# A change to a kernel

A Trainium2 kernel in raw Bass. Each change is traced through the code before it is run; then its result is given, and at the end why.

## The inputs

From the reference program:

~~~python
kernel_name = 'mk_xattn_ffn_d2_seqx_r4_cd0e2e'
~~~

The reference program's inputs, by name, type and shape:

~~~text
x: float32 [16, 256, 256]
itok_S_0_31: int32 [256]
ctx_1024: float32 [16, 256, 256]
mask_1x1xSxS2_fk1: float32 [1, 1, 256, 256]
L0_ffn_w_red: float32 [256, 16]
L0_ffn_wg: float32 [8, 16]
L0_ffn_W1: float32 [8, 256, 512]
L0_ffn_b1: float32 [8, 512]
L0_ffn_W2: float32 [8, 512, 256]
L0_ffn_b2: float32 [8, 256]
L1_xattn_Wq: float32 [256, 256]
L1_xattn_bq: float32 [256]
L1_xattn_Wk: float32 [256, 256]
L1_xattn_bk: float32 [256]
L1_xattn_Wv: float32 [256, 256]
L1_xattn_bv: float32 [256]
L1_xattn_Wo: float32 [256, 256]
L1_xattn_bo: float32 [256]
L1_ffn_gate_w: float32 [1024, 256]
L1_ffn_up_w: float32 [1024, 256]
L1_ffn_down_w: float32 [256, 1024]
L1_ffn_s_in: float32 [1]
L1_ffn_s_in_down: float32 [1]
~~~

## The kernel

This version passes the check below. Parts that the changes do not touch are left out, as marked.

~~~python
from contextlib import ExitStack
import numpy as np
import concourse.bass as bass
from concourse import mybir
ALU = mybir.AluOpType
ACT = mybir.ActivationFunctionType
AX = mybir.AxisListType
F32 = mybir.dt.float32
BF16 = mybir.dt.bfloat16
I32 = mybir.dt.int32
I16 = mybir.dt.int16
U32 = mybir.dt.uint32
P = 128
EPS = 1e-5
# ... lines 15 to 18 left out
class Steps:
    def __init__(self, eng, sem):
        self.eng, self.sem, self.n, self.i, self.per, self.start = eng, sem, 0, None, 0, 0
    def enter(self, i, per):
        self.i, self.per, self.start = i, per, self.n
    def leave(self, times):
        assert self.n - self.start == self.per, (self.n - self.start, self.per)
        self.n = self.start + self.per * times
        self.i = None
    def put(self, ins):
        ins.then_inc(self.sem, 1)
        self.n += 1
        return self.n
    def need(self, n=None):
        n = self.n if n is None else n
        self.eng.wait_ge(self.sem, n if self.i is None else self.i * self.per + n)
# ... lines 35 to 41 stand in the diff
    DC = D // P
    E1 = NB
    E2 = W1.shape[1]
    H2 = W1.shape[3]
    HC2 = H2 // P
    NTILE = NT // P
    GR = wgT.shape[0]
    JS = P // NB
    JU = JS // 2
    PU = P // 2
    NCH = -(-((S + E1 * (JU - 1)) // JU) // 2)
    NCH = -(-NCH // 8) * 8
    NG = NCH // 4
    NIX = NCH + 8
    ROWW = D + E2 + 4
    C_LG, C_MR, C_ID = D, D + E2, D + E2 + 2
    R2 = NT + P
# ... lines 59 to 62 left out
    HD = D // NH
# ... lines 64 to 70 left out
    XB = NB + 1
    rows_d = nc.dram_tensor("rows_by_expert", (E2 * R2 + P, ROWW), F32).ap()
    x2_d = nc.dram_tensor("x_after_ffn", (NT, D), F32).ap()
    es = ExitStack()
    with es:
        def sb(name, shape, dt=F32, stack=es):
            return stack.enter_context(nc.sbuf_tensor(name, shape, dt))
        def sem(name):
# ... lines 79 to 85 stand in the diff
        before = sb("before", [P, P])
        iota_c = sb("iota_c", [P, P])
        iota_r = sb("iota_r", [P, 1])
        iota_ri = sb("iota_ri", [P, 1], I32)
        onesb = sb("onesb", [P, P], BF16)
        beforeb = sb("beforeb", [P, P], BF16)
        jslot = sb("jslot", [P, JS, NB])
        region = sb("region", [P, E2])
# ... lines 94 to 100 stand in the diff
        WoS = sb("WoS", [P, DC, D])
        bqS = sb("bqS", [P, DC])
# ... lines 103 to 112 left out
        ea = ExitStack()
        W1s = sb("W1s", [P, E2, DC, H2], F32, ea)
# ... lines 115 to 123 left out
        chkb = sb("chkb", [E1, P], F32, ea)
# ... lines 125 to 129 left out
        sp1 = sb("sp1", [P, 2], F32, ea)
        lmat = sb("lmat", [P, 2, P], F32, ea)
        rmat = sb("rmat", [P, 2, NIX], F32, ea)
        pm16i = sb("pm16i", [P, 1], I32, ea)
        pmS = sb("pmS", [P, 1], F32, ea)
        valid = sb("valid", [P, NIX], F32, ea)
        inv = sb("inv", [P, NIX], F32, ea)
        idxf = sb("idxf", [P, NIX], F32, ea)
        idxu = sb("idxu", [P, NIX], U32, ea)
        nid1 = sb("nid1", [P, NIX], F32, ea)
        ecmp = W2s[0:1, E2 - 2:E2].rearrange("p e c d -> p (e c d)")[:, 0:2 * NIX * E1].rearrange("p (n e) -> p n e", e=E1)
        ecf = sb("ecf", [1, 2 * NIX], F32, ea)
        eci = sb("eci", [1, 2 * NIX], I32, ea)
        wredT_s = sb("wredT_s", [GR, D], F32, ea)
# ... lines 144 to 158 stand in the diff
        amf = sb("amf", [P, 4], F32, ea)
        oh = sb("oh", [P, 4, E2], F32, ea)
# ... lines 161 to 167 stand in the diff
        bcmp = sb("bcmp", [1, 2, NSX, E2], F32, ea)
        bt = sb("bt", [1, 4, NSX], F32, ea)
# ... lines 170 to 177 stand in the diff
        num = sb("num", [P, 4, E2], F32, ea)
# ... lines 179 to 203 left out
        cb = sb("cb", [P, DC, S], F32, eg)
# ... lines 205 to 236 left out
        ec.close()
# ... lines 238 to 254 stand in the diff
        s_cb, s_cxn, s_ct, s_cxt, s_ck, s_cke, s_cq, s_cqe, s_cv, s_cve = [
            sem(n) for n in ("s_cb", "s_cxn", "s_ct", "s_cxt", "s_ck", "s_cke", "s_cq", "s_cqe", "s_cv", "s_cve")]
        s_S, s_sub, s_exp, s_pT, s_pTe, s_pv, s_cn, s_cT, s_cTe, s_wo, s_fin = [
            sem(n) for n in ("s_S", "s_sub", "s_exp", "s_pT", "s_pTe", "s_pv", "s_cn", "s_cT", "s_cTe", "s_wo", "s_fin")]
        s_add = sem("s_add")
        s_cdone = sem("s_cdone")
        s_ctx, s_bnd, s_bndA, s_flag, s_vg, s_vn = [sem(n) for n in ("s_ctx", "s_bnd", "s_bndA", "s_flag", "s_vg", "s_vn")]
        n_cb, n_xn, n_ct, n_xt, n_kv, n_kb, n_q, n_qe = [sem(n) for n in ("n_cb", "n_xn", "n_ct", "n_xt", "n_kv", "n_kb", "n_q", "n_qe")]
        n_S, n_add, n_sub, n_exp, n_pT, n_pTe, n_pv = [sem(n) for n in ("n_S", "n_add", "n_sub", "n_exp", "n_pT", "n_pTe", "n_pv")]
        n_cn, n_cT, n_cTe, n_wo, n_fin = [sem(n) for n in ("n_cn", "n_cT", "n_cTe", "n_wo", "n_fin")]
# ... lines 265 to 268 left out
        s_h, s_ue, s_gs, s_hu = sem("s_h"), sem("s_ue"), sem("s_gs"), sem("s_hu")
        s_out = sem2("s_out")
        N_CONST = 12
        block = es.enter_context(nc.Block())
        @block.sync
        def _(sp):
            def load_expert(e):
                sp.dma_start(W1s[:, bass.ds(e, 1)], W1[:, bass.ds(e, 1)]).then_inc(s_w, 16)
                sp.dma_start(W2s[:, bass.ds(e, 1)], W2[:, bass.ds(e, 1)]).then_inc(s_w, 16)
            sp.dma_start(itoki[:], itok).then_inc(s_itok, 16)
# ... lines 279 to 289 stand in the diff
            sp.dma_start(WkS[:], WkT).then_inc(s_cw, 16)
# ... lines 291 to 293 left out
            sp.dma_start(bkS[:], bk).then_inc(s_cw, 16)
# ... lines 295 to 316 stand in the diff
                    r = sp.value_load(b_row[0:1, bass.ds(g * 4 + u, 1)], min_val=0, max_val=E2 * R2)
                    sp.dma_start(row[h][:, u, :], rows_d[bass.ds(r, P), :]).then_inc(s_ld[h], 16)
# ... lines 319 to 336 left out
            with sp.Fori(0, NTILE // 4) as i:
                for k in range(2):
                    sp.wait_ge(s_y, i * 4 + (2 * k + 2))
                    sp.dma_start(out[bass.ds(i * 4 * P + 2 * k * P, 2 * P), :].rearrange("(t p) d -> p t d", p=P),
                                 yo[:, k]).then_inc(s_out[k], 16)
            for k in range(2):
                sp.wait_ge(s_out[k], 16 * (NTILE // 4) + 16)
# ... lines 344 to 407 stand in the diff
                        pool.wait_ge(s_x2, i * 8 + (h * 4 + u + 1))
                        pool.sem_inc(s_idle, 1)
                        pool.indirect_dma_start(x2_d, bass.IndirectOffsetOnAxis(ap=niU[:, h, u:u + 1], axis=0),
                                                row[h][:, u, 0:D], None, bounds_check=NT - 1,
                                                oob_is_err=False).then_inc(s_sc2[h], 16)
            pool.wait_ge(s_bnd, 1)
            pool.partition_all_reduce(boundA[:], bound[:], P, bass.bass_isa.ReduceOp.max).then_inc(s_bndA, 1)
# ... lines 415 to 421 left out
            with pool.If(narrow == 1):
# ... lines 423 to 425 left out
                def context(bt, h):
                    pool.tensor_copy(nCB[h][:], ctxs[:, bass.ds(bt, 1), :, S - KW:S].rearrange("p o c s -> p (o c) s")
                                     .unsqueeze(2).broadcast_to([P, DC, 2, KW])).then_inc(n_cb, 1)
# ... lines 429 to 433 left out
                pool.wait_ge(n_kv, NB + 2)
            with pool.Else():
# ... lines 436 to 442 stand in the diff
            pool.drain().then_inc(s_cdone, 1)
# ... lines 444 to 456 left out
        @block.scalar
# ... lines 458 to 489 stand in the diff
                act.dma_start(rows_d[bass.ds(r, P), :], zeros[:]).then_inc(s_zd, 16)
            act.activation(tscr[:], tscr[:], ACT.Gelu)
            def scores_rows(g, h):
                act.wait_ge(s_dl, g + 1)
                act.activation(th[:], dl[:], ACT.Tanh, scale=0.5).then_inc(s_th, 1)
                for p in range(2):
                    act.wait_ge(s_tb, g * 2 + (p + 1))
                    act.copy(xt[h][:, 2 * p:2 * p + 2].rearrange("p u c t -> p (u c t)"), bank[p][:]).then_inc(s_xtb, 1)
# ... lines 498 to 618 left out
            with act.Fori(0, NTILE // 4) as i:
                def hidden_out(u):
                    act.wait_ge(s_hT, i * 4 + (u + 1))
                    act.copy(hqT[:, u % 2].rearrange("p c t -> p (c t)"), bank[6][:].bitcast(BF16)).then_inc(s_hTe, 1)
# ... lines 623 to 626 left out
                for u in range(4):
# ... lines 628 to 684 stand in the diff
                    for v in range(u + 1):
                        pe.matmul(bank[7][:, u * E2:(u + 1) * E2], (beforeb if v == u else onesb)[:], ohb[:, v, :],
                                  start=v == 0, stop=v == u)
# ... lines 688 to 706 stand in the diff
                pe.wait_ge(s_xb, g * 4 + 4)
                for p in range(2):
# ... lines 709 to 715 stand in the diff
                for h in range(2):
# ... lines 717 to 719 left out
                    def up(u):
                        ex = expert(u)
# ... lines 722 to 734 left out
                    def down(u):
                        ex = expert(u)
# ... lines 737 to 990 left out
        def _(v):
            st = Steps(v, s_v)
            tt, ts, red = v.tensor_tensor, v.tensor_scalar, v.tensor_reduce
            def bc(ap, n):
# ... lines 995 to 1021 stand in the diff
            st.link(tt(posq[:], posq[:], ohs[:], ALU.mult))
            st.link(red(pos1[:], posq[:], AX.X, ALU.add))
# ... lines 1024 to 1027 left out
            for c in range(2):
                ts(lmat[:, c, :], jslot[:].rearrange("p j b -> p (j b)"), pos1f[:, 2 + c:3 + c], sp1[:, c:c + 1],
# ... lines 1030 to 1070 stand in the diff
                st.link(ins)
                v.sem_inc(s_idle, 1)
                for u in range(4):
                    ins = v.max_index(i8[:, u, :], m8[:, u, :], R[:, u, C_LG:C_LG + E2])
# ... lines 1075 to 1127 stand in the diff
            st.link(ts(ncki[:], ncki[:], P.bit_length() - 1, None, ALU.logical_shift_right))
# ... lines 1129 to 1142 left out
            st.link(ts(b_exp[:], bt[:, 0], float(E2 - 1), None, ALU.min))
            ts(b_row[:], bt[:, 3], float(E2 * R2), None, ALU.min).then_inc(s_btab, 1)
            v.wait_ge(s_btab, 1)
# ... lines 1146 to 1152 stand in the diff
            red(bound[:, 5:6], maskS[:], AX.XY, ALU.max, apply_absolute_value=True)
            red(mrow[:, 0, :], maskS[:, :, 0:S - KW], AX.X, ALU.max)
            st.link(red(mrow[:, 1, :], maskS[:, :, S - KW:S], AX.X, ALU.max))
            st.link(tt(mrow[:, 2, :], mrow[:, 0, :], mrow[:, 1, :], ALU.subtract))
            red(bound[:, 6:7], mrow[:, 2, :], AX.X, ALU.max).then_inc(s_bnd, 1)
            v.wait_ge(s_w, 16 * (2 * E2 + 2))
            def prepare(g, h, idx):
                R = row[h]
                v.wait_ge(s_ld[h], idx * 64 + 64)
# ... lines 1162 to 1168 stand in the diff
                v.tensor_copy(niU[:, h, :], niF[:, 1, :])
# ... lines 1170 to 1176 left out
                v.sem_inc(s_idle, 1)
            prepare(0, 0, 0)
            with v.Fori(0, NG2 // 2) as i:
                st.enter(i, 2 * 8)
                for h in range(2):
# ... lines 1182 to 1184 left out
                    def hidden(u):
                        ex = expert(u)
# ... lines 1187 to 1447 left out
            def group(g, last_results):
                rows_norm(g + 1)
                v.wait_ge(s_h, g * 4 + 4)
                scales([rows4, pair(0), pair(1)])
                rows_values()
                if last_results:
                    results(g - 1)
                values(*((hq[p][:], pair(p)[0], wraw[:, p, :], 2, NB2, 4 * NBX + 2 * NB2 * p, s_hu, s_hq) for p in range(2)))
# ... lines 1456 to 1467 left out
def kernel(x, itok_S_0_31, ctx_1024, mask_1x1xSxS2_fk1, L0_ffn_w_red, L0_ffn_wg, L0_ffn_W1, L0_ffn_b1, L0_ffn_W2,
# ... lines 1469 to 1473 left out
    A = np.asarray
    B, S, D = x.shape
    NH, HD = 16, D // 16
# ... lines 1477 to 1483 left out
    bv[:, 0:HD] = A(L1_xattn_bv).reshape(NH, HD)
    FF = L1_ffn_gate_w.shape[0]
    arrays = {
# ... lines 1487 to 1492 stand in the diff
        "W1": c(A(L0_ffn_W1).reshape(8, D // P, P, -1).transpose(2, 0, 1, 3)),
        "b1": c(A(L0_ffn_b1)),
        "W2": c(A(L0_ffn_W2).reshape(8, -1, P, D).transpose(2, 0, 1, 3)),
# ... lines 1496 to 1517 left out
~~~

## The check

Each version is built for the chip and then run in the instruction-level simulator with its race detector on. The run must end, and the outputs must be finite and agree with the reference within bounds. A version can fail by a data race, a semaphore race, a deadlock, NaN or inf, wrong values, a read of memory that it has not written, or a refusal by the build. The simulator fills memory that was never written with NaN and refuses most reads of bytes that still belong to an earlier tile.

## Change 1, to the kernel above

~~~diff
--- before.py
+++ after.py
@@ -35,7 +35,7 @@
     def link(self, ins):
         self.put(ins)
         self.need()
-def two_layers_kernel(nc, x, itok, ctxT, mask, w_redT, wgT, W1, b1, W2, b2,
+def two_layers_kernel(nc, x, itok, ctxT, ctxO, mask, w_redT, wgT, W1, b1, W2, b2,
                       WqT, bq, WkT, bk, WvT, bv, WoT, bo, gate_w, up_w, down_w, s_in, s_in_down, out):
     NT, D = x.shape
     NB, S = ctxT.shape[1], ctxT.shape[3]
@@ -79,7 +79,10 @@
             return es.enter_context(nc.semaphore(name))
         def sem2(name):
             return [sem(f"{name}{h}") for h in range(2)]
-        bank = [es.enter_context(nc.psum_tensor(f"bank{i}", [P, 512], F32)) for i in range(8)]
+        bank = [es.enter_context(nc.psum_tensor(f"bank{i}", [P, 512], F32)) for i in range(2)]
+        quad = es.enter_context(nc.psum_tensor("quad", [P, 4, 512], F32))
+        bank += [quad[:, i] for i in range(4)]
+        bank += [es.enter_context(nc.psum_tensor(f"bank{i}", [P, 512], F32)) for i in range(6, 8)]
         ident = sb("ident", [P, P])
         identb = sb("identb", [P, P], BF16)
         ones = sb("ones", [P, P])
@@ -94,7 +97,8 @@
         zeros = sb("zeros", [P, ROWW])
         epsc = sb("epsc", [P, 1])
         tscr = sb("tscr", [P, 1])
-        ctxs = sb("ctxs", [P, XB, DC, S])
+        CW = S + 2 * E2
+        ctxs = sb("ctxs", [P, XB, DC, CW])
         WqS = sb("WqS", [P, DC, D])
         WkS = sb("WkS", [P, DC, D])
         WvS = sb("WvS", [P, DC, NH * VW])
@@ -144,15 +148,18 @@
         wgT_s = sb("wgT_s", [GR, E2], F32, ea)
         wg2 = sb("wg2", [GR, E2], F32, ea)
         rnorm = sb("rnorm", [P, 2, E2], F32, ea)
-        gw = sb("gw", [P, DC, E2], F32, ea)
-        ic = sb("ic", [P, 2, 4], U32, ea)
-        xg = [sb(f"xg{h}", [P, 4, D], F32, ea) for h in range(2)]
-        row = [sb(f"row{h}", [P, 4, ROWW], F32, ea) for h in range(2)]
-        xn = [sb(f"xn{k}", [P, 4, D], F32, ea) for k in range(2)]
-        xt = [sb(f"xt{k}", [P, 4, DC, P], F32, ea) for k in range(2)]
+        wmean = sb("wmean", [GR, 2], F32, ea)
+        gwp = sb("gwp", [P, DC, 32], F32, ea)
+        xg = [sb(f"xg{h}", [P, 4, D], F32, ea) for h in range(3)]
+        row = [sb(f"row{h}", [P, 4, ROWW], F32, ea) for h in range(3)]
+        xn0 = sb("xn0", [P, 4, D], F32, ea)
+        xts = sb("xts", [P, 2, 4, DC, P], F32, ea)
+        xt = [xts[:, k] for k in range(2)]
         bst = sb("bst", [P, 2, 4, 6], F32, ea)
-        mv = sb("mv", [P, 4, 2], F32, ea)
-        rs = sb("rs", [P, 4], F32, ea)
+        mv = sb("mv", [P, 2, 4, 2], F32, ea)
+        rs = sb("rs", [P, 2, 4], F32, ea)
+        nmr = sb("nmr", [P, 2, 4], F32, ea)
+        lgt = sb("lgt", [P, 4, 2 * E2], F32, ea)
         ohb = sb("ohb", [P, 4, E2], BF16, ea)
         m8 = sb("m8", [P, 4, 8], F32, ea)
         i8 = sb("i8", [P, 4, 8], U32, ea)
@@ -161,7 +168,7 @@
         cnt = sb("cnt", [P, E2], F32, ea)
         pq = sb("pq", [P, 4, E2], F32, ea)
         pf = sb("pf", [P, 4], F32, ea)
-        pi = sb("pi", [P, 2, 4], U32, ea)
+        pi = sb("pi", [P, 3, 4], U32, ea)
         zi = sb("zi", [1, E2], I32, ea)
         nck = sb("nck", [P, 4, E2], F32, ea)
         ncki = sb("ncki", [P, E2], I32, ea)
@@ -170,8 +177,11 @@
         b_row = sb("b_row", [1, NSX], I32, ea)
         b_exp = sb("b_exp", [1, NSX], I32, ea)
         hid = sb("hid", [P, 4, H2], F32, ea)
-        xz = hid[:].rearrange("p u h -> p (u h)").rearrange("p (u z c t) -> p u z c t", u=4, z=2, c=DC)
+        xz = [hid[:].rearrange("p u h -> p (u h)").rearrange("p (u z c t) -> p u z c t", u=4, z=2, c=DC),
+              xts[:].rearrange("p k u c t -> p (k u c t)").rearrange("p (u z c t) -> p u z c t", u=4, z=2, c=DC)]
+        ctxN = W1s[:].rearrange("p e c h -> p (e c h)").rearrange("p (e c d) -> p e c d", e=NB, c=DC)
         hidT = sb("hidT", [P, 2, HC2, P], F32, ea)
+        gexT = hidT[:].rearrange("p k c t -> p k (c t)")
         lmx = sb("lmx", [P, 4], F32, ea)
         dl = sb("dl", [P, 4, E2], F32, ea)
         th = sb("th", [P, 4, E2], F32, ea)
@@ -238,17 +248,20 @@
         s_const, s_itok, s_w, s_gatew, s_zero0 = sem("s_const"), sem("s_itok"), sem("s_w"), sem("s_gatew"), sem("s_zero0")
         s_v, s_p = sem("s_v"), sem("s_p")
         s_pe0, s_dv0, s_sq0 = sem("s_pe0"), sem("s_dv0"), sem("s_sq0")
-        s_tab, s_ic = sem("s_tab"), sem("s_ic")
-        s_gath, s_scat = sem2("s_gath"), sem2("s_scat")
-        s_st, s_sd, s_xn, s_t, s_xt = sem2("s_st"), sem2("s_sd"), sem2("s_xn"), sem2("s_t"), sem2("s_xt")
-        s_mm, s_x1, s_lg, s_oh, s_rk, s_pos = sem("s_mm"), sem("s_x1"), sem("s_lg"), sem("s_oh"), sem("s_rk"), sem("s_pos")
+        s_tab, s_ctn = sem("s_tab"), sem2("s_ctn")
+        s_gath, s_scat = [[sem(f"{n}{k}") for k in range(3)] for n in ("s_gath", "s_scat")]
+        s_st, s_sd = sem2("s_st"), sem2("s_sd")
+        s_nmr, s_xn, s_t, s_xt = sem("s_nmr"), sem("s_xn"), sem("s_t"), sem("s_xt")
+        s_cen, s_gw, s_gwc, s_ge1, s_get, s_ge2, s_gex, s_eci = [
+            sem(n) for n in ("s_cen", "s_gw", "s_gwc", "s_ge1", "s_get", "s_ge2", "s_gex", "s_eci")]
+        s_mm, s_x1, s_oh, s_rk, s_pos = sem("s_mm"), sem("s_x1"), sem("s_oh"), sem("s_rk"), sem("s_pos")
         s_ziv, s_zd, s_btab = sem("s_ziv"), sem("s_zd"), sem("s_btab")
         s_ld, s_sc2 = sem2("s_ld"), sem2("s_sc2")
         s_dl, s_th, s_xb, s_tb, s_xtb = sem("s_dl"), sem("s_th"), sem("s_xb"), sem("s_tb"), sem("s_xtb")
         s_h1, s_hb, s_ge, s_ht, s_hte, s_o, s_ot, s_x2 = (sem("s_h1"), sem("s_hb"), sem("s_ge"), sem("s_ht"), sem("s_hte"),
                                                           sem("s_o"), sem("s_ot"), sem("s_x2"))
         s_bdone = sem("s_bdone")
-        s_free, s_idle = sem("s_free"), sem("s_idle")
+        s_idle = sem("s_idle")
         s_cw, s_kbz = sem("s_cw"), sem("s_kbz")
         s_cx = [sem(f"s_cx{k}") for k in range(NTILE // 4)]
         s_cst, s_csd = sem("s_cst"), sem("s_csd")
@@ -279,11 +292,13 @@
             sp.dma_start(wredT_s[:], w_redT).then_inc(s_gatew, 16)
             sp.dma_start(wgT_s[:], wgT).then_inc(s_gatew, 16)
             for b0 in range(0, NB, 4):
-                sp.dma_start(ctxs[:, b0:b0 + 4], ctxT[:, b0:b0 + 4]).then_inc(s_ctx, 16)
+                sp.dma_start(ctxN[:, b0:b0 + 4], ctxO[:, b0:b0 + 4]).then_inc(s_ctn[b0 // 8], 16)
+            for b0 in range(0, NB, 4):
+                sp.dma_start(ctxs[:, b0:b0 + 4, :, 0:S], ctxT[:, b0:b0 + 4]).then_inc(s_ctx, 16)
             sp.wait_ge(s_const, N_CONST)
             sp.dma_start(rows_d[E2 * R2:E2 * R2 + P, :], zeros[:]).then_inc(s_zero0, 16)
-            for h in range(2):
-                sp.wait_ge(s_gath[h], 64)
+            for k in range(3):
+                sp.wait_ge(s_gath[k], 64)
             sp.dma_start(b1s[:], b1.rearrange("e h -> (e h)").partition_broadcast(P).rearrange("p (e h) -> p e h", e=E2)).then_inc(s_w, 16)
             sp.dma_start(b2s[:], b2.rearrange("e h -> (e h)").partition_broadcast(P).rearrange("p (e h) -> p e h", e=E2)).then_inc(s_w, 16)
             sp.dma_start(WqS[:], WqT).then_inc(s_cw, 16)
@@ -295,22 +310,18 @@
             sp.dma_start(bvS[:], bv.partition_broadcast(P)).then_inc(s_cw, 16)
             sp.dma_start(boS[:], bo.partition_broadcast(P)).then_inc(s_cw, 16)
             sp.dma_start(maskS[:], mask).then_inc(s_cw, 16)
-            for e in range(E2 - NG // 2):
+            sp.wait_ge(s_ge1, 2)
+            for e in range(E2):
+                sp.wait_ge(s_x1, 2 * e + 2)
                 load_expert(e)
-            sp.sem_inc(s_free, 2)
-            with sp.Fori(0, NG // 2) as i:
-                for h in range(2):
-                    sp.wait_ge(s_scat[h], i * 64 + 64)
-                    sp.sem_inc(s_free, 1)
-                load_expert(i + (E2 - NG // 2))
             sp.wait_ge(s_ziv, 1)
             for e in range(0, E2, 2):
                 r = sp.value_load(zi[0:1, e:e + 1], min_val=0, max_val=E2 * R2)
                 sp.dma_start(rows_d[bass.ds(r, P), :], zeros[:]).then_inc(s_zd, 16)
             sp.wait_ge(s_zero0, 16)
             sp.wait_ge(s_btab, 1)
-            for h in range(2):
-                sp.wait_ge(s_scat[h], 64 * (NG // 2))
+            for k in range(3):
+                sp.wait_ge(s_scat[k], 64 * len(range(k, NG, 3)))
             sp.wait_ge(s_zd, 16 * E2)
             def load_group(g, h):
                 for u in range(4):
@@ -344,64 +355,60 @@
         @block.gpsimd
         def _(pool):
             st = Steps(pool, s_p)
-            pool.memset(ident[:], 0.0)
-            pool.memset(ones[:], 1.0)
-            pool.memset(zeros[:], 0.0).then_inc(s_const, 1)
-            st.link(pool.memset(epsc[:], EPS))
+            pool.iota(iota_c[:], pattern=[[1, P]], base=0, channel_multiplier=0,
+                      allow_small_or_imprecise_dtypes=True).then_inc(s_const, 1)
+            st.link(pool.memset(ones[:], 1.0))
+            pool.affine_select(out=before[:], in_=ones[:], compare_op=ALU.is_gt, fill=0.0, base=0,
+                               pattern=[[1, P]], channel_multiplier=-1).then_inc(s_const, 1)
+            pool.iota(jslot[:], pattern=[[1, JS], [0, NB]], base=0, channel_multiplier=0,
+                      allow_small_or_imprecise_dtypes=True).then_inc(s_const, 1)
+            pool.iota(sp1[:], pattern=[[P, 2]], base=1, channel_multiplier=1,
+                      allow_small_or_imprecise_dtypes=True).then_inc(s_const, 1)
+            pool.iota(iota_ri[:], pattern=[[0, 1]], base=0, channel_multiplier=1).then_inc(s_const, 1)
+            st.link(pool.memset(ident[:], 0.0))
             pool.affine_select(out=ident[:], in_=ident[:], compare_op=ALU.not_equal, fill=1.0, base=0,
                                pattern=[[-1, P]], channel_multiplier=1).then_inc(s_const, 1)
-            pool.affine_select(out=before[:], in_=ones[:], compare_op=ALU.is_gt, fill=0.0, base=0,
-                               pattern=[[1, P]], channel_multiplier=-1).then_inc(s_const, 1)
-            pool.iota(iota_c[:], pattern=[[1, P]], base=0, channel_multiplier=0,
-                      allow_small_or_imprecise_dtypes=True).then_inc(s_const, 1)
+            pool.memset(epsc[:], EPS)
+            pool.memset(tscr[:], 1.0)
+            pool.memset(gwp[:], 0.0).then_inc(s_const, 1)
+            pool.memset(zeros[:], 0.0).then_inc(s_const, 1)
             pool.iota(iota_r[:], pattern=[[0, 1]], base=0, channel_multiplier=1,
-                      allow_small_or_imprecise_dtypes=True).then_inc(s_const, 1)
-            pool.iota(iota_ri[:], pattern=[[0, 1]], base=0, channel_multiplier=1).then_inc(s_const, 1)
-            pool.iota(jslot[:], pattern=[[1, JS], [0, NB]], base=0, channel_multiplier=0,
                       allow_small_or_imprecise_dtypes=True).then_inc(s_const, 1)
             pool.iota(region[:], pattern=[[R2, E2]], base=0, channel_multiplier=0,
                       allow_small_or_imprecise_dtypes=True).then_inc(s_const, 1)
-            pool.memset(tscr[:], 1.0).then_inc(s_const, 1)
-            pool.wait_ge(s_const, 9)
+            pool.wait_ge(s_const, 10)
             pool.tensor_copy(identb[:], ident[:])
             pool.tensor_copy(onesb[:], ones[:])
             pool.tensor_copy(beforeb[:], before[:]).then_inc(s_const, 1)
-            pool.iota(sp1[:], pattern=[[P, 2]], base=1, channel_multiplier=1,
-                      allow_small_or_imprecise_dtypes=True).then_inc(s_const, 1)
             st.link(pool.affine_select(out=ownh[:], in_=ones[:, 0:HG], compare_op=ALU.is_ge, fill=0.0, base=0,
                                        pattern=[[-HD, HG]], channel_multiplier=1))
             st.link(pool.affine_select(out=ownh[:], in_=ownh[:], compare_op=ALU.is_ge, fill=0.0, base=HD - 1,
                                        pattern=[[HD, HG]], channel_multiplier=-1))
+            pool.memset(hid[:], 0.0)
+            pool.memset(xts[:], 0.0)
             pool.memset(ctxs[:, NB:XB], 0.0).then_inc(s_const, 1)
-            def gather(g, h):
-                pool.tensor_copy(ic[:, h, :], idxu[:, bass.ds(g * 4, 4)]).then_inc(s_ic, 1)
-                pool.wait_ge(s_ic, g + 1)
+            def gather(g):
                 pool.sem_inc(s_idle, 1)
                 for u in range(4):
-                    pool.indirect_dma_start(xg[h][:, u, :], None, x,
-                                            bass.IndirectOffsetOnAxis(ap=ic[:, h, u:u + 1], axis=0)).then_inc(s_gath[h], 16)
-            pool.wait_ge(s_tab, 1)
-            for h in range(2):
-                gather(h, h)
-            def scatter(g, h):
+                    pool.indirect_dma_start(xg[g % 3][:, u, :], None, x,
+                                            bass.IndirectOffsetOnAxis(ap=idxu[:, 4 * g + u:4 * g + u + 1], axis=0)).then_inc(s_gath[g % 3], 16)
+            def scatter(g):
                 pool.wait_ge(s_pos, g + 1)
                 pool.sem_inc(s_idle, 1)
                 for u in range(4):
-                    pool.indirect_dma_start(rows_d, bass.IndirectOffsetOnAxis(ap=pi[:, h, u:u + 1], axis=0),
-                                            row[h][:, u, :], None, bounds_check=E2 * R2 - 1,
-                                            oob_is_err=False).then_inc(s_scat[h], 16)
-            def gather_ahead(g, h):
-                pool.wait_ge(s_x1, g * 2 + 2)
-                gather(g + 2, h)
-            gather_ahead(0, 0)
-            with pool.Fori(0, NG // 2 - 1) as i:
-                for h in range(2):
-                    gather_ahead(i * 2 + (h + 1), 1 - h)
-                    scatter(i * 2 + h, h)
-            scatter(NG - 2, 0)
-            scatter(NG - 1, 1)
-            pool.wait_ge(s_gath[0], 64 * (NG // 2) + 64)
-            pool.wait_ge(s_gath[1], 64 * (NG // 2))
+                    pool.indirect_dma_start(rows_d, bass.IndirectOffsetOnAxis(ap=pi[:, g % 3, u:u + 1], axis=0),
+                                            row[g % 3][:, u, :], None, bounds_check=E2 * R2 - 1,
+                                            oob_is_err=False).then_inc(s_scat[g % 3], 16)
+            pool.wait_ge(s_tab, 1)
+            for g in range(3):
+                gather(g)
+            for g in range(NG):
+                if g:
+                    scatter(g - 1)
+                if g + 3 < NG:
+                    pool.wait_ge(s_x1, 2 * g + 2)
+                    gather(g + 3)
+            scatter(NG - 1)
             with pool.Fori(0, NG2 // 2) as i:
                 for h in range(2):
                     for u in range(4):
@@ -436,7 +443,7 @@
                 pool.sem_inc(s_cv, 1)
                 with pool.Fori(0, NB) as b:
                     pool.wait_ge(s_cv, b + 1)
-                    pool.tensor_copy(cb[:], ctxs[:, bass.ds(b, 1), :, :].rearrange("p o c s -> p (o c) s")).then_inc(s_cb, 1)
+                    pool.tensor_copy(cb[:], ctxs[:, bass.ds(b, 1), :, 0:S].rearrange("p o c s -> p (o c) s")).then_inc(s_cb, 1)
                 pool.wait_ge(s_cv, NB + 1)
             pool.wait_ge(s_wmx, 1)
             pool.partition_all_reduce(gmx[:, 3:6], gmx[:, 0:3], P, bass.bass_isa.ReduceOp.max).then_inc(s_war, 1)
@@ -458,32 +465,45 @@
         def _(act):
             act.wait_ge(s_const, N_CONST)
             act.activation(tscr[:], epsc[:], ACT.Sqrt)
-            act.wait_ge(s_pe0, 1)
+            act.wait_ge(s_pe0, 2)
             act.activation(rnorm[:, 0, :], bank[7][:, 0:E2], ACT.Sqrt).then_inc(s_sq0, 1)
-            def evacuate(g, k):
+            act.wait_ge(s_gw, 1)
+            for c in range(DC):
+                ins = act.copy(ctxs[:, 0:NB, c, S:S + E2], gwp[:, c, 0:E2].unsqueeze(1).broadcast_to([P, NB, E2]))
+            ins.then_inc(s_gwc, 1)
+            for b in range(2):
+                act.wait_ge(s_ge1, b + 1)
+                act.copy(gexT[:, b, :], bank[4 + b]).then_inc(s_get, 1)
+            def evacuate(g):
                 for p in range(2):
-                    act.wait_ge(s_t[k], g * 2 + (p + 1))
-                    if k == 0:
-                        for z in range(2):
-                            ins = act.copy(xz[:, 2 * p:2 * p + 2, z, :, z * PU:(z + 1) * PU],
-                                           bank[p][:].rearrange("p (u c t) -> p u c t", u=2, c=DC)[..., z * PU:(z + 1) * PU])
-                        ins.then_inc(s_xt[0], 1)
-                        continue
-                    act.copy(xt[k][:, 2 * p:2 * p + 2].rearrange("p u c t -> p (u c t)"), bank[4 * k + p][:]).then_inc(s_xt[k], 1)
-            def deviations(g, k, h):
+                    act.wait_ge(s_t, g * 2 + (p + 1))
+                    for z in range(2):
+                        ins = act.copy(xz[g % 2][:, 2 * p:2 * p + 2, z, :, z * PU:(z + 1) * PU],
+                                       bank[p][:].rearrange("p (u c t) -> p u c t", u=2, c=DC)[..., z * PU:(z + 1) * PU])
+                    ins.then_inc(s_xt, 1)
+            def deviations(g, k):
                 act.wait_ge(s_st[k], g + 1)
-                var = row[h][:, :, C_MR + 1] if k else mv[:, :, 1]
+                var = row[g % 3][:, :, C_MR + 1] if k else mv[:, g % 2, :, 1]
                 act.activation(var, var, ACT.Sqrt, bias=epsc[:, 0:1]).then_inc(s_sd[k], 1)
-            act.wait_ge(s_tab, 1)
-            deviations(0, 0, 0)
-            evacuate(0, 0)
-            with act.Fori(0, NG // 2) as i:
-                for h in range(2):
-                    g = i * 2 + h
-                    deviations(g + 1, 0, 1 - h)
-                    evacuate(g + 1, 0)
-                    deviations(g, 1, h)
-                    evacuate(g, 1)
+            def normalised(g):
+                act.wait_ge(s_nmr, g + 1)
+                for u in range(4):
+                    ins = act.activation(xn0[:, u, :], xg[g % 3][:, u, :], ACT.Identity, bias=nmr[:, g % 2, u:u + 1],
+                                         scale=rs[:, g % 2, u:u + 1])
+                    if u % 2:
+                        ins.then_inc(s_xn, 1)
+            deviations(0, 0)
+            normalised(0)
+            deviations(1, 0)
+            evacuate(0)
+            normalised(1)
+            for g in range(NG):
+                if g + 1 < NG:
+                    evacuate(g + 1)
+                deviations(g, 1)
+                if g + 2 < NG:
+                    deviations(g + 2, 0)
+                    normalised(g + 2)
             act.wait_ge(s_ziv, 1)
             for e in range(1, E2, 2):
                 r = act.value_load(zi[0:1, e:e + 1], min_val=0, max_val=E2 * R2)
@@ -628,57 +648,66 @@
                     hidden_out(u)
         @block.tensor
         def _(pe):
-            pe.wait_ge(s_const, N_CONST)
+            pe.wait_ge(s_const, 2)
             pe.wait_ge(s_dv0, 1)
-            pe.matmul(bank[7][:, 0:E2], ones[0:GR, :], wg2[:], start=True, stop=True).then_inc(s_pe0, 1)
-            pe.wait_ge(s_dv0, 2)
             pe.matmul(bank[0][:, 0:E1], before[:], ohs[:, 0, :], start=True, stop=True)
             pe.matmul(bank[0][:, E1:2 * E1], before[:], ohs[:, 1, :], start=True, stop=False)
             pe.matmul(bank[0][:, E1:2 * E1], ones[:], ohs[:, 0, :], start=False, stop=True)
             for c in range(2):
                 ins = pe.matmul(bank[1][0:E1, 0:1], ohs[:, c, :], ones[:, 0:1], start=c == 0, stop=c == 1)
             ins.then_inc(s_pe0, 1)
+            pe.wait_ge(s_cen, 1)
+            pe.matmul(bank[7][:, 0:E2], ones[0:GR, :], wg2[:], start=True, stop=True).then_inc(s_pe0, 1)
+            pe.wait_ge(s_dv0, 2)
+            pe.matmul(bank[2][:, 0:E1], chkb[:], before[0:E1, 0:E1], start=True, stop=True)
+            pe.matmul(bank[2][:, E1:2 * E1], chkb[:], before[0:E1, 0:E1], start=True, stop=False)
+            pe.wait_ge(s_const, 6)
+            pe.matmul(bank[2][:, E1:2 * E1], chkb[:], ident[0:E1, 0:E1], start=False, stop=True).then_inc(s_pe0, 1)
             for c in range(DC):
                 ins = pe.matmul(bank[6][:, c * E2:(c + 1) * E2], wredT_s[:, c * P:(c + 1) * P], wgT_s[:], start=True, stop=True)
             ins.then_inc(s_pe0, 1)
             pe.wait_ge(s_dv0, 3)
-            pe.matmul(bank[2][:, 0:E1], chkb[:], before[0:E1, 0:E1], start=True, stop=True)
-            pe.matmul(bank[2][:, E1:2 * E1], chkb[:], before[0:E1, 0:E1], start=True, stop=False)
-            pe.matmul(bank[2][:, E1:2 * E1], chkb[:], ident[0:E1, 0:E1], start=False, stop=True).then_inc(s_pe0, 1)
-            pe.wait_ge(s_dv0, 4)
             for c in range(2):
                 ins = pe.matmul(bank[3][:, 0:NIX], lmat[:, c, :], rmat[:, c, :], start=c == 0, stop=c == 1)
             ins.then_inc(s_pe0, 1)
-            pe.wait_ge(s_tab, 1)
+            pe.wait_ge(s_gw, 1)
+            for b in range(2):
+                pe.wait_ge(s_ctn[b], 32)
+                for c in range(DC):
+                    for j in range(4):
+                        e = 8 * b + 2 * j
+                        ins = pe.matmul(bank[4 + b][32 * j:32 * j + 32, :], gwp[:, c, :], ctxN[:, e:e + 2, c, :],
+                                        start=c == 0, stop=c == DC - 1)
+                ins.then_inc(s_ge1, 1)
+            for b in range(2):
+                pe.wait_ge(s_get, b + 1)
+                for n in range(4):
+                    ins = pe.transpose(bank[6 + b][:, n * P:(n + 1) * P], gexT[:, b, n * P:(n + 1) * P], ident[:])
+                ins.then_inc(s_ge2, 1)
+            pe.wait_ge(s_const, N_CONST)
+            pe.wait_ge(s_eci, 1)
             pe.wait_ge(s_ctx, 16 * (NB // 4))
-            def turn(g, k):
+            pe.wait_ge(s_gwc, 1)
+            pe.wait_ge(s_gex, 1)
+            def turn(g):
                 for p in range(2):
-                    pe.wait_ge(s_xn[k], g * 4 + (2 * p + 2))
+                    pe.wait_ge(s_xn, g * 2 + (p + 1))
                     for u in range(2):
                         for c in range(DC):
-                            ins = pe.transpose(bank[4 * k + p][:, (u * DC + c) * P:(u * DC + c + 1) * P],
-                                               xn[k][:, 2 * p + u, c * P:(c + 1) * P], ident[:])
-                    ins.then_inc(s_t[k], 1)
-            def products(g):
-                for u in range(4):
-                    if u % 2 == 0:
-                        pe.wait_ge(s_xt[0], g * 2 + (u // 2 + 1))
-                    o = (u % 2) * D
+                            ins = pe.transpose(bank[p][:, (u * DC + c) * P:(u * DC + c + 1) * P],
+                                               xn0[:, 2 * p + u, c * P:(c + 1) * P], ident[:])
+                    ins.then_inc(s_t, 1)
+            def products(g, p):
+                if g:
+                    pe.wait_ge(s_x1, (g - 1) * 2 + (p + 1))
+                for u in (2 * p, 2 * p + 1):
                     for z in range(2):
-                        ex = pe.value_load(eci[0:1, bass.ds((g * 4 + u) * 2 + z, 1)], min_val=0, max_val=E1 - 1)
+                        ex = pe.value_load(eci[0:1, (g * 4 + u) * 2 + z:(g * 4 + u) * 2 + z + 1], min_val=0, max_val=E1 - 1)
                         for c in range(DC):
-                            ins = pe.matmul(bank[2 + u // 2][:, o:o + D], xz[:, u, z, c, :],
+                            ins = pe.matmul(quad[:, u, 0:CW], xz[g % 2][:, u, z, c, :],
                                             ctxs[:, bass.ds(ex, 1), c, :].rearrange("p o s -> p (o s)"),
                                             start=z + c == 0, stop=z + c == DC)
-                    if u % 2:
-                        ins.then_inc(s_mm, 1)
-            def logits(g):
-                pe.wait_ge(s_xt[1], g * 2 + 2)
-                for u in range(4):
-                    for c in range(DC):
-                        ins = pe.matmul(bank[6][:, u * E2:(u + 1) * E2], xt[1][:, u, c, :], gw[:, c, :],
-                                        start=c == 0, stop=c == DC - 1)
-                ins.then_inc(s_lg, 1)
+                ins.then_inc(s_mm, 1)
             def ranks(g):
                 pe.wait_ge(s_oh, g + 1)
                 for u in range(4):
@@ -688,19 +717,15 @@
                 for v in range(4):
                     ins = pe.matmul(bank[7][:, 4 * E2:5 * E2], onesb[:], ohb[:, v, :], start=v == 0, stop=v == 3)
                 ins.then_inc(s_rk, 1)
-            def group(g, ranks_before=True):
-                products(g)
-                if ranks_before:
+            turn(0)
+            for g in range(NG):
+                pe.wait_ge(s_xt, g * 2 + 2)
+                products(g, 0)
+                if g + 1 < NG:
+                    turn(g + 1)
+                if g:
                     ranks(g - 1)
-                turn(g + 1, 0)
-                turn(g, 1)
-                logits(g)
-            turn(0, 0)
-            group(0, False)
-            with pe.Fori(0, NG // 2 - 1) as i:
-                for h in range(2):
-                    group(i * 2 + (h + 1))
-            group(NG - 1)
+                products(g, 1)
             ranks(NG - 1)
             pe.wait_ge(s_w, 16 * (2 * E2 + 2))
             def rows_in(g, h):
@@ -709,7 +734,7 @@
                     for u in range(2):
                         for c in range(DC):
                             ins = pe.transpose(bank[p][:, (u * DC + c) * P:(u * DC + c + 1) * P],
-                                               xn[0][:, 2 * p + u, c * P:(c + 1) * P], ident[:])
+                                               xn0[:, 2 * p + u, c * P:(c + 1) * P], ident[:])
                     ins.then_inc(s_tb, 1)
             rows_in(0, 0)
             with pe.Fori(0, NG2 // 2) as i:
@@ -995,27 +1020,31 @@
                 return ap.unsqueeze(2).broadcast_to([ap.shape[0], ap.shape[1], n])
             def bm(ap, n):
                 return ap.unsqueeze(1).broadcast_to([ap.shape[0], n, ap.shape[1]])
-            v.wait_ge(s_const, N_CONST)
-            st.link(v.memset(hid[:], 0.0))
-            v.wait_ge(s_gatew, 32)
-            tt(wg2[:], wgT_s[:], wgT_s[:], ALU.mult).then_inc(s_dv0, 1)
             v.wait_ge(s_itok, 16)
             st.link(v.tensor_copy(itf[:], itoki[:]))
             st.link(ts(neg[:], itf[:], 0.0, float(E1), ALU.is_lt, ALU.mult))
             st.link(tt(itf[:], itf[:], neg[:], ALU.add))
             st.link(ts(itf[:], itf[:], 0.0, float(E1 - 1), ALU.max, ALU.min))
+            v.wait_ge(s_const, 1)
+            st.need()
             tt(ohs[:], bm(iota_c[:, 0:E1], 2), bc(itf[:], E1), ALU.is_equal).then_inc(s_dv0, 1)
-            v.wait_ge(s_pe0, 2)
+            v.wait_ge(s_gatew, 32)
+            tt(wg2[:], wgT_s[:], wgT_s[:], ALU.mult)
+            st.link(red(wmean[:, 0:1], wredT_s[:], AX.X, ALU.add))
+            st.link(ts(wmean[:, 1:2], wmean[:, 0:1], 1.0 / D, None, ALU.mult))
+            ts(wredT_s[:], wredT_s[:], wmean[:, 1:2], None, ALU.subtract).then_inc(s_cen, 1)
+            v.wait_ge(s_pe0, 1)
             st.link(ts(chki[:], bank[1][0:E1, 0:1], float(JU - 1), None, ALU.add))
             st.link(ts(chki[:], chki[:], JU.bit_length() - 1, None, ALU.logical_shift_right))
             st.link(v.tensor_copy(chkf[:], chki[:]))
+            v.wait_ge(s_const, 2)
+            st.need()
             ts(chkb[:], ones[0:E1, :], chkf[:, 0:1], None, ALU.mult).then_inc(s_dv0, 1)
-            v.wait_ge(s_sq0, 1)
-            st.link(ts(rnorm[:, 0, :], rnorm[:, 0, :], 1e-4, None, ALU.max))
-            st.link(v.reciprocal(rnorm[:, 1, :], rnorm[:, 0, :]))
+            v.wait_ge(s_const, 5)
+            st.link(ts(pm16i[:], iota_ri[:], NB - 1, None, ALU.bitwise_and))
+            st.link(v.tensor_copy(pmS[:], pm16i[:]))
+            st.link(ts(pmS[:], pmS[:], float(S), -1.0, ALU.mult, ALU.add))
             v.wait_ge(s_pe0, 3)
-            st.link(tt(gw[:], bank[6][:, 0:DC * E2].rearrange("p (c e) -> p c e", c=DC), bm(rnorm[:, 1, :], DC), ALU.mult))
-            v.wait_ge(s_pe0, 4)
             st.link(v.tensor_copy(cse[:].rearrange("p c e -> p (c e)"), bank[2][:, 0:2 * E1]))
             st.link(v.scalar_tensor_tensor(posq[:], bm(cse[:, 0, :], 2), float(JU),
                                            bank[0][:, 0:2 * E1].rearrange("p (c e) -> p c e", c=2), ALU.mult, ALU.add))
@@ -1030,41 +1059,71 @@
                    ALU.is_equal, ALU.mult)
                 ins = ts(rmat[:, c, :], iota_c[:, 0:NIX], pos1f[:, c:c + 1], None, ALU.is_equal)
             ins.then_inc(s_dv0, 1)
-            st.link(ts(pm16i[:], iota_ri[:], NB - 1, None, ALU.bitwise_and))
-            st.link(v.tensor_copy(pmS[:], pm16i[:]))
-            st.link(ts(pmS[:], pmS[:], float(S), None, ALU.mult))
+            v.wait_ge(s_sq0, 1)
+            st.link(ts(rnorm[:, 0, :], rnorm[:, 0, :], 1e-4, None, ALU.max))
+            st.link(v.reciprocal(rnorm[:, 1, :], rnorm[:, 0, :]))
+            v.wait_ge(s_pe0, 4)
+            v.wait_ge(s_const, 7)
+            st.need()
+            tt(gwp[:, :, 0:E2], bank[6][:, 0:DC * E2].rearrange("p (c e) -> p c e", c=DC), bm(rnorm[:, 1, :], DC),
+               ALU.mult).then_inc(s_gw, 1)
+            v.wait_ge(s_pe0, 5)
+            st.link(ts(idxf[:], bank[3][:, 0:NIX], 1.0, pmS[:, 0:1], ALU.max, ALU.add))
+            v.tensor_copy(idxu[:], idxf[:]).then_inc(s_tab, 1)
             st.link(tt(ecmp, bc(iota_c[0:1, 0:2 * NIX], E1), bm(cse[0:1, 1, :], 2 * NIX), ALU.is_ge))
             st.link(red(ecf[:], ecmp, AX.X, ALU.add))
-            st.link(ts(eci[:], ecf[:], float(E1 - 1), None, ALU.min))
-            v.wait_ge(s_pe0, 5)
+            ts(eci[:], ecf[:], float(E1 - 1), None, ALU.min).then_inc(s_eci, 1)
             st.link(ts(valid[:], bank[3][:, 0:NIX], 0.0, None, ALU.is_gt))
             st.link(ts(inv[:], valid[:], -FAR, FAR, ALU.mult, ALU.add))
-            st.link(ts(idxf[:], bank[3][:, 0:NIX], -1.0, 0.0, ALU.add, ALU.max))
-            st.link(ts(idxf[:], idxf[:], pmS[:, 0:1], None, ALU.add))
-            st.link(ts(nid1[:], idxf[:], 1.0, None, ALU.add))
-            st.link(v.tensor_copy(cnt[:], region[:]))
-            for h in range(2):
-                st.link(v.memset(row[h][:, :, C_ID:ROWW], 0.0))
-            v.tensor_copy(idxu[:], idxf[:]).then_inc(s_tab, 1)
-            def stats1(g, h, idx):
-                v.wait_ge(s_gath[h], idx * 64 + 64)
-                for u in range(4):
-                    ins = v.bn_stats(bst[:, 0, u, :], xg[h][:, u, :])
+            ts(nid1[:], idxf[:], 1.0, None, ALU.add)
+            v.wait_ge(s_const, 10)
+            v.tensor_copy(cnt[:], region[:])
+            for k in range(3):
+                st.link(v.memset(row[k][:, :, C_ID:ROWW], 0.0))
+            for b in range(2):
+                v.wait_ge(s_ge2, b + 1)
+                for q in range(2):
+                    ins = v.tensor_copy(ctxs[:, 8 * b + q:8 * b + q + 7:2, :, S + E2:CW],
+                                        bank[6 + b][:, 2 * q * P:(2 * q + 2) * P]
+                                        .rearrange("p (c j e) -> p j c e", c=DC, e=32)[..., 0:E2])
+            ins.then_inc(s_gex, 1)
+            def stats1(g):
+                v.wait_ge(s_gath[g % 3], 64 * (g // 3) + 64)
+                for u in range(4):
+                    ins = v.bn_stats(bst[:, 0, u, :], xg[g % 3][:, u, :])
                 st.link(ins)
                 v.sem_inc(s_idle, 1)
                 for u in range(4):
-                    ins = v.bn_aggr(mv[:, u, :], bst[:, 0, u, :])
+                    ins = v.bn_aggr(mv[:, g % 2, u, :], bst[:, 0, u, :])
                 ins.then_inc(s_st[0], 1)
-            def norm1(g, h):
+            def inverses(g):
                 v.wait_ge(s_sd[0], g + 1)
-                st.link(v.reciprocal(rs[:], mv[:, :, 1]))
-                for u in range(4):
-                    ts(xn[0][:, u, :], xg[h][:, u, :], mv[:, u, 0:1], rs[:, u:u + 1], ALU.subtract, ALU.mult).then_inc(s_xn[0], 1)
-            stats1(0, 0, 0)
-            norm1(0, 0)
-            def choice(g, R):
-                v.wait_ge(s_lg, g + 1)
-                st.link(v.tensor_copy(R[:, :, C_LG:C_LG + E2], bank[6][:, 0:4 * E2].rearrange("p (u e) -> p u e", u=4)))
+                st.link(v.reciprocal(rs[:, g % 2, :], mv[:, g % 2, :, 1]))
+                v.scalar_tensor_tensor(nmr[:, g % 2, :], mv[:, g % 2, :, 0], -1.0, rs[:, g % 2, :],
+                                       ALU.mult, ALU.mult).then_inc(s_nmr, 1)
+            def sums(g, p):
+                R = row[g % 3]
+                v.wait_ge(s_mm, g * 2 + (p + 1))
+                tt(R[:, 2 * p:2 * p + 2, 0:D], xg[g % 3][:, 2 * p:2 * p + 2, :], quad[:, 2 * p:2 * p + 2, 0:D], ALU.add)
+                v.tensor_copy(lgt[:, 2 * p:2 * p + 2, :], quad[:, 2 * p:2 * p + 2, S:CW]).then_inc(s_x1, 1)
+            def row_stats(g):
+                R = row[g % 3]
+                v.wait_ge(s_x1, g * 2 + 2)
+                for u in range(4):
+                    ins = v.bn_stats(bst[:, 1, u, :], R[:, u, 0:D])
+                st.link(ins)
+                v.sem_inc(s_idle, 1)
+                for u in range(4):
+                    ins = v.bn_aggr(R[:, u, C_MR:C_MR + 2], bst[:, 1, u, :])
+                ins.then_inc(s_st[1], 1)
+                v.tensor_copy(R[:, :, C_ID], nid1[:, 4 * g:4 * g + 4])
+                st.link(tt(lgt[:, :, 0:E2], lgt[:, :, 0:E2], bc(mv[:, g % 2, :, 1], E2), ALU.mult))
+                st.link(tt(lgt[:, :, 0:E2], lgt[:, :, 0:E2], lgt[:, :, E2:2 * E2], ALU.add))
+            def choice(g):
+                R = row[g % 3]
+                v.wait_ge(s_sd[1], g + 1)
+                st.link(v.reciprocal(R[:, :, C_MR + 1], R[:, :, C_MR + 1]))
+                st.link(tt(R[:, :, C_LG:C_LG + E2], lgt[:, :, 0:E2], bc(R[:, :, C_MR + 1], E2), ALU.mult))
                 v.sem_inc(s_idle, 1)
                 for u in range(4):
                     ins = v.max(m8[:, u, :], R[:, u, C_LG:C_LG + E2])
@@ -1075,53 +1134,33 @@
                 st.link(ins)
                 st.link(v.tensor_copy(amf[:], i8[:, :, 0]))
                 st.link(tt(oh[:], bm(iota_c[:, 0:E2], 4), bc(amf[:], E2), ALU.is_equal))
-                tt(ohb[:], oh[:], bc(valid[:, bass.ds(g * 4, 4)], E2), ALU.mult).then_inc(s_oh, 1)
-            def places(g, h):
+                tt(ohb[:], oh[:], bc(valid[:, 4 * g:4 * g + 4], E2), ALU.mult).then_inc(s_oh, 1)
+            def places(g):
                 v.wait_ge(s_rk, g + 1)
                 st.link(tt(pq[:], bank[7][:, 0:4 * E2].rearrange("p (u e) -> p u e", u=4), bm(cnt[:], 4), ALU.add))
                 st.put(tt(cnt[:], cnt[:], bank[7][:, 4 * E2:5 * E2], ALU.add))
                 st.link(tt(pq[:], pq[:], ohb[:], ALU.mult))
                 st.link(red(pf[:], pq[:], AX.X, ALU.add))
-                st.link(tt(pf[:], pf[:], inv[:, bass.ds(g * 4, 4)], ALU.add))
-                v.tensor_copy(pi[:, h, :], pf[:]).then_inc(s_pos, 1)
-            def group(g, h, gathers, before=True):
-                R = row[h]
-                if before:
-                    choice(g - 1, row[1 - h])
-                else:
-                    v.wait_ge(s_t[0], 2)
-                stats1(g + 1, 1 - h, gathers)
-                norm1(g + 1, 1 - h)
-                v.wait_ge(s_free, g + 1)
-                for p in range(2):
-                    v.wait_ge(s_mm, g * 2 + (p + 1))
-                    tt(R[:, 2 * p:2 * p + 2, 0:D], xg[h][:, 2 * p:2 * p + 2, :],
-                       bank[2 + p][:].rearrange("p (u d) -> p u d", u=2), ALU.add).then_inc(s_x1, 1)
-                v.wait_ge(s_x1, g * 2 + 2)
-                for u in range(4):
-                    ins = v.bn_stats(bst[:, 1, u, :], R[:, u, 0:D])
-                st.link(ins)
-                v.sem_inc(s_idle, 1)
-                for u in range(4):
-                    ins = v.bn_aggr(R[:, u, C_MR:C_MR + 2], bst[:, 1, u, :])
-                ins.then_inc(s_st[1], 1)
-                v.tensor_copy(R[:, :, C_ID], nid1[:, bass.ds(g * 4, 4)])
-                v.wait_ge(s_sd[1], g + 1)
-                st.link(v.reciprocal(R[:, :, C_MR + 1], R[:, :, C_MR + 1]))
-                for u in range(4):
-                    ts(xn[1][:, u, :], R[:, u, 0:D], R[:, u, C_MR:C_MR + 1], R[:, u, C_MR + 1:C_MR + 2],
-                       ALU.subtract, ALU.mult).then_inc(s_xn[1], 1)
-                if before:
-                    places(g - 1, 1 - h)
-            group(0, 0, 0, False)
-            with v.Fori(0, NG // 2 - 1) as i:
-                st.enter(i, 2 * 14)
-                for h in range(2):
-                    group(i * 2 + (h + 1), 1 - h, i + 1)
-                st.leave(NG // 2 - 1)
-            group(NG - 1, 1, NG // 2)
-            choice(NG - 1, row[1])
-            places(NG - 1, 1)
+                st.link(tt(pf[:], pf[:], inv[:, 4 * g:4 * g + 4], ALU.add))
+                v.tensor_copy(pi[:, g % 3, :], pf[:]).then_inc(s_pos, 1)
+            for g in range(2):
+                stats1(g)
+                inverses(g)
+            for g in range(NG):
+                if g >= 3:
+                    v.wait_ge(s_scat[g % 3], 64 * (g // 3))
+                sums(g, 0)
+                if g:
+                    places(g - 1)
+                sums(g, 1)
+                row_stats(g)
+                if g + 2 < NG:
+                    stats1(g + 2)
+                choice(g)
+                if g + 2 < NG:
+                    inverses(g + 2)
+            places(NG - 1)
+            v.wait_ge(s_pos, NG)
             v.tensor_copy(zi[:], cnt[0:1, :]).then_inc(s_ziv, 1)
             st.link(tt(nck[:, 0, :], cnt[:], region[:], ALU.subtract))
             st.link(ts(ncki[:], nck[:, 0, :], float(P - 1), None, ALU.add))
@@ -1146,7 +1185,7 @@
             v.wait_ge(s_cw, 16 * 9)
             st.link(ts(maskS[:], maskS[:], -1.0e9, None, ALU.mult))
             st.link(v.memset(bound[:], 0.0))
-            for n, a in enumerate((WqS[:], WkS[:], ctxs[:, 0:NB].rearrange("p b c s -> p (b c) s"))):
+            for n, a in enumerate((WqS[:], WkS[:], ctxs[:, 0:NB, :, 0:S].rearrange("p b c s -> p (b c) s"))):
                 red(bound[:, n:n + 1], a, AX.XY, ALU.max, apply_absolute_value=True)
             for n, a in enumerate((bqS[:], bkS[:])):
                 red(bound[:, 3 + n:4 + n], a, AX.X, ALU.max, apply_absolute_value=True)
@@ -1162,7 +1201,7 @@
                 st.link(red(lmx[:], R[:, :, C_LG:C_LG + E2], AX.X, ALU.max))
                 tt(dl[:], R[:, :, C_LG:C_LG + E2], bc(lmx[:], E2), ALU.subtract).then_inc(s_dl, 1)
                 for u in range(4):
-                    ts(xn[0][:, u, :], R[:, u, 0:D], R[:, u, C_MR:C_MR + 1], R[:, u, C_MR + 1:C_MR + 2],
+                    ts(xn0[:, u, :], R[:, u, 0:D], R[:, u, C_MR:C_MR + 1], R[:, u, C_MR + 1:C_MR + 2],
                        ALU.subtract, ALU.mult).then_inc(s_xb, 1)
                 st.link(ts(niF[:, 1, :], R[:, :, C_ID], 0.0, FAR, ALU.is_equal, ALU.mult))
                 st.link(v.scalar_tensor_tensor(niF[:, 1, :], R[:, :, C_ID], -1.0, niF[:, 1, :], ALU.add, ALU.add))
@@ -1487,6 +1526,7 @@
         "x": c(A(x).reshape(B * S, D)),
         "itok": c(A(itok_S_0_31).reshape(S // P, P).T),
         "ctxT": c(A(ctx_1024).transpose(2, 0, 1).reshape(D // P, P, B, S).transpose(1, 2, 0, 3)),
+        "ctxO": c(A(ctx_1024).reshape(B, S // P, P, D).transpose(2, 0, 1, 3)),
         "mask": c(A(mask_1x1xSxS2_fk1).reshape(S // P, P, S).transpose(1, 0, 2)),
         "w_redT": c(A(L0_ffn_w_red).T),
         "wgT": c(A(L0_ffn_wg).T),
~~~

### Trace

1. The hunks in order.
 - Signature: adds `ctxO`.
 - PSUM: `quad` [P,4,512] takes the place of banks 2..5.
 - SBUF: `ctxs` rows widen to CW = S+2·E2. `gw` and `ic` go; `wmean`, `gwp`, `nmr`, `lgt` arrive. `xg`, `row`, `pi` get three slots, `xn0` has one, and `mv`, `rs` have two. `xz` becomes two views (over `hid` and `xts`), `ctxN` lies over `W1s`, `gexT` over `hidT`.
 - Semaphores: `s_ic`, `s_lg`, `s_free` go. New: `s_ctn`, `s_nmr`, `s_cen`, `s_gw`, `s_gwc`, `s_ge1`, `s_get`, `s_ge2`, `s_gex`, `s_eci`.
 - Sync: `ctxO` loads; expert loads paced by `s_x1`.
 - Pool: constants reordered, gather and scatter unrolled.
 - Scalar: normalisation moved there.
 - Tensor: gate products formed ahead, logits inside the expert matmul.
 - Vector: new setup and unrolled groups.
 - Host: `ctxO` array.

2. Sizes. The two-piece transposes into one bank give DC=2, D=256, and the old D-wide outputs fed by S columns give S=256. NB=16, E2=8, so CW=272. H2=512, since `hid` holds 4·2·2·128 = 2048 floats. JS=8, JU=4; ceil(304/4)=76, halved 38, rounded 40; NG=10, NIX=48. `ctxN` needs 16·2·256=8192 floats; `W1s` has 8·2·512=8192. `xts` has 2048, `gexT` 2·512. The views fit.

3. Does `s_const` still reach 12 with each partial wait meaning what it needs? The order is iota_c 1, before 2, jslot 3, sp1 4, iota_ri 5, ident 6, gwp 7, zeros 8, iota_r 9, region 10, beforeb 11, ctxs tail 12. Vector waits 1 for iota_c, 2 for ones, 5 before `iota_ri` (jslot and sp1 also in), 7 before writing gwp, 10 for region. Tensor waits 2, then 6 before `ident`. The memsets of `hid` and `xts` precede increment 12, which ACT awaits. Closed for the printed uses.

4. Setup handshake. PE increments `s_pe0`: 1 chunk counts, 2 gate norm, 3 bank 2, 4 bank 6, 5 bank 3. Vector increments `s_dv0`: 1 ohs, 2 chkb, 3 rmat. PE's `s_cen` wait needs no `s_pe0`; chkb needs 1; posq needs 3; lmat/rmat follow; PE's bank 3 needs dv0=3. ACT waits pe0=2. No cycle.

5. Are setup banks read out before reuse? Bank 3 is still read by `valid` after `s_eci`, but PE also waits `s_gex`, incremented later on Vector after linked steps, before `products(0,0)` writes quad 1. Bank 7's norm is read by ACT before `s_sq0`, which precedes `s_gw`. Bank 6 is read by the op that increments `s_gw`. Banks 4 and 5 are read by ACT before `s_get`. Closed.

6. Four groups open in bank 4: outputs `[32*j:32*j+32]`, c outer, each with start at c=0. Would j=1's start clear j=0's bits? The Trainium skill's PSUM page makes the zero region bank × written quadrants, and groups in different quadrants independent. Starts 0/32/64/96 are legal column tiles. N = 2·256 = 512, one bank. Closed.

7. Layout of the gate result. The free index is q·256+c·128+d, so n=2q+c; after transpose the columns are (j, e32). The copy goes to `8*b+q:8*b+q+7:2`, i.e. 8b+q+2j, four entries, order j,c,e on both sides. Contraction: `ctxO[p,b,c,d]` = ctx[b,cP+p,d], against gwp over the same s. Right.

8. Algebra. `wredT_s` minus its mean over D makes gate columns sum to zero. Then x1·g = sd·(xn·g) + xn·(C g), and the logit is that divided by the second deviation. `mv[...,1]` holds sqrt(var+eps) when multiplied, after `s_sd[0]`. `choice` multiplies by the reciprocal of C_MR+1. Equivalent to normalising.

9. Indices: max(pos,1)+pm·S−1 equals the old max(pos−1,0)+pm·S; nid1 adds one.

10. Group loop, PE against ACT. `turn(g+1)` writes banks 0/1 after `s_xt` ≥ 2g+2, so group g is evacuated. `evacuate(g+1)` fills xz[(g+1)%2], last read by `products(g-1,1)`, issued before `turn(g+1)`; the Trainium skill's TensorE page states that matmuls complete in program order. `normalised(g+2)` overwrites xn0 after `evacuate(g+1)` saw s_t=2g+4. For g=0, 4 and 9 the counts match; at g=9 the guards drop the calls.

11. PSUM quad halves. `products(g,p)` waits s_x1 ≥ 2(g−1)+p+1, raised by the second reader, the `lgt` copy. Vector's halves cover exactly banks 2,3 or 4,5. s_mm is 2g+p+1. CW=272 sits in one bank per u. Closed.

12. Three-slot rings. Vector at g=3 awaits s_scat[0]=64, g=9 awaits 192; totals awaited by sync are 4,3,3 scatters. `pi[g%3]` is rewritten in `places(g)`, after that same wait. `gather(g+3)` waits s_x1=2g+2, after all readers of xg[g%3]. `stats1(g+2)` rewrites mv[g%2] after `row_stats(g)` read it with links; `inverses(g+2)` rewrites rs/nmr after s_mm implied ACT's use.

13. Deadlock? In V's g=1, `stats1(3)` needs gather 3, issued at s_x1=2. `places(g-1)` needs ranks(g−1), which follows turn(g+1) needing normalised(g+1), which needs inverses(g+1) from Vector's g−1. `choice(g)` needs ACT's deviations(g,1) after evacuate(g+1), whose turn precedes products(g,1). Each edge goes back. Expert load e waits s_x1=2e+2, at most 16 of 20.

14. Overlays. Expert 0 overwrites ctxN after s_ge1=2. Experts 6 and 7 overwrite `ecmp` after s_x1=14, long past its use. `ctxs` columns come from DMA (s_ctx), ACT (s_gwc), Vector (s_gex) and Pool (s_const 12), all awaited by PE. ctxN halves await 32 each.

15. ohb and bank 7: choice(g) writes ohb after places(g−1) waited s_rk; ranks(g) waits s_oh, behind that read. `nid1` and `cnt` carry no link, but linked ops follow before use.

16. Space and registers: growth near 7 KiB; the total cannot be formed from printed lines. PE value_loads rise from 32 to 80 in unrolled code; nothing printed limits them. These leave a small doubt.

17. Forecast: no fault found in counts, lifetimes or algebra. The riskiest new access is products(0) into bank 3 after `valid` reads it late, closed by `pe.wait_ge(s_gex, 1)`. A pass is expected, with a residual chance of a build refusal.

Verdict before the run: it passes the check (chance of passing: 77 in 100).

### Result

The version passed the check. It also gave the right result on a Trainium2 chip.

## Why change 1 passed

A near version failed with a data race:

~~~text
RaceCondition: Single-core race (core 0)
WRITE(pi) without proper synchronization with prior op READ(pi) that updates s_scat1 to 144, but this WRITE only waited on s_scat1 >= 128.
Prior Instruction I-834 :  PL DMACopy out=[dt.float32@rows_by_expert_set:[[268, 33920], [1, 268]]] in=[dt.float32@row1_set:[[1072, 128], [1, 268]], dt.uint32@pi_set+4:[[8, 128], [1, 1]], R[Pool_val_33791_832]] queue=qPoolDynamic mode=Copy oob_is_err=False cce_op=AluOpType.bypass single_packet=False ant_dge_precooked=False  update:S[s_scat1]+=16
Current Instruction I-6114 : DVE TensorCopy wait:S[s_v]>=190 out=[dt.uint32@pi_set+4:[[8, 128], [1, 4]]] in=[dt.float32@pf_set:[[4, 128], [1, 4]]]  update:S[s_pos]++1
~~~

From that version to this one:

~~~diff
--- before.py
+++ after.py
@@ -169,5 +169,5 @@
         pq = sb("pq", [P, 4, E2], F32, ea)
         pf = sb("pf", [P, 4], F32, ea)
-        pi = sb("pi", [P, 2, 4], U32, ea)
+        pi = sb("pi", [P, 3, 4], U32, ea)
         zi = sb("zi", [1, E2], I32, ea)
         nck = sb("nck", [P, 4, E2], F32, ea)
@@ -397,5 +397,5 @@
                 pool.sem_inc(s_idle, 1)
                 for u in range(4):
-                    pool.indirect_dma_start(rows_d, bass.IndirectOffsetOnAxis(ap=pi[:, g % 2, u:u + 1], axis=0),
+                    pool.indirect_dma_start(rows_d, bass.IndirectOffsetOnAxis(ap=pi[:, g % 3, u:u + 1], axis=0),
                                             row[g % 3][:, u, :], None, bounds_check=E2 * R2 - 1,
                                             oob_is_err=False).then_inc(s_scat[g % 3], 16)
@@ -1143,5 +1143,5 @@
                 st.link(red(pf[:], pq[:], AX.X, ALU.add))
                 st.link(tt(pf[:], pf[:], inv[:, 4 * g:4 * g + 4], ALU.add))
-                v.tensor_copy(pi[:, g % 2, :], pf[:]).then_inc(s_pos, 1)
+                v.tensor_copy(pi[:, g % 3, :], pf[:]).then_inc(s_pos, 1)
             for g in range(2):
                 stats1(g)
~~~

The reuse that separates the two versions is `pi`, which the scatter DMAs read as offsets. The printed sizes give NG = 10. Vector opens trip g with `v.wait_ge(s_scat[g % 3], 64 * (g // 3))` when g >= 3, which proves group g-3 landed. `places(g)` writes `pi[:, g % 3, :]` later still, so a three-slot ring is covered. For g = 9, slot 0 was last read by group 6, and trip 9 waited for 192, which is groups 0, 3 and 6.

The near version kept two slots. Inside the loop that held, because `places(g)` runs in trip g+1, whose wait covers group g-2. `places(3)`, for example, runs in trip 4 after s_scat1 >= 64. After the loop no trip 10 exists, so `places(NG - 1)` writes slot 1 while group 7 may still be reading it. The message agrees. The read of `pi_set+4` with `row1_set` takes s_scat1 to 144, which is 128 from groups 1 and 4 plus group 7's first 16. Vector had only waited for 128, in trip 7.

The deciding rule is that the reader DMA's own increment frees its offset buffer. It comes from the message, and the Trainium skill's DMA page likewise makes the completion semaphore the ordering an author has.

The trace in hindsight. The forecast was right. Step 12 decided it: it matched the `pi[g%3]` rewrite to the scatter wait, with 192 at g=9 and totals of 4, 3 and 3 scatters. It did not single out the last `places`, which runs after the loop, though its reason covers that call. Step 17 named bank 3 as the riskiest access, while the near run shows that two slots of `pi` are too few.

Step 16 left open the space total and the 80 unrolled expert loads on PE. The clean build and the right result on the chip settle both for this version. The space total rested on left-out lines.

To carry over. When a loop with DMA-read offset buffers is unrolled into a ring, match the slot count of every buffer to the completion wait that frees it, and check separately the call after the loop, which has no next trip's wait.
